# A change to a kernel

A Trainium2 kernel in raw Bass. Each change is traced through the code before it is run; then its result is given, and at the end why.

## The inputs

From the reference program:

~~~python
kernel_name = 'mk_xattn_ffn_d2_seqx_r4_6cc0a0'
~~~

The reference program's inputs, by name, type and shape:

~~~text
x: float32 [4, 512, 256]
ctx_768: float32 [4, 1024, 192]
L0_xattn_w_q: float32 [256, 1024]
L0_xattn_w_k: float32 [192, 1024]
L0_xattn_w_v: float32 [192, 1024]
L0_xattn_w_o: float32 [1024, 256]
L0_xattn_b_o: float32 [256]
L0_ffn_gate_weight: float32 [32, 256]
L0_ffn_e_score_correction_bias: float32 [32]
L0_ffn_experts_gate_up: float32 [32, 256, 256]
L0_ffn_experts_down: float32 [32, 256, 128]
L0_ffn_shared_gate_w: float32 [256, 256]
L0_ffn_shared_up_w: float32 [256, 256]
L0_ffn_shared_down_w: float32 [256, 256]
L1_xattn_Wq: float32 [256, 1024]
L1_xattn_Wk: float32 [192, 1024]
L1_xattn_Wv: float32 [192, 1024]
L1_xattn_Wo: float32 [1024, 256]
L1_xattn_bo: float32 [256]
L1_ffn_up: float32 [8, 512, 256]
L1_ffn_gate: float32 [8, 512, 256]
L1_ffn_down: float32 [8, 256, 512]
L1_ffn_router: float32 [8, 256]
L1_ffn_w_up_s: float32 [512, 256]
L1_ffn_w_gate_s: float32 [512, 256]
L1_ffn_w_down_s: float32 [256, 512]
~~~

## The kernel

This version passes the check below. Parts that the changes do not touch are left out, as marked.

~~~python
import concourse.bass as bass
from concourse import mybir
from contextlib import ExitStack
F32 = mybir.dt.float32
F32R = mybir.dt.float32r
I32 = mybir.dt.int32
ALU = mybir.AluOpType
ACT = mybir.ActivationFunctionType
AX = mybir.AxisListType
ds = bass.ds
P = 128
BATCH, SEQ, DIM = 4, 512, 256
SKV, CTXD = 1024, 192
HEADS, DH = 16, 64
TOK = BATCH * SEQ
NT = TOK // P
KD = DIM // P
HP = HEADS // 2
QT = SEQ // P
# ... lines 20 to 22 left out
BANK = 512
BLK = TOK // BANK
# ... lines 25 to 32 left out
SORTED = LAYERS[1]
TILES = NT + SORTED["experts"] - 1
HID = SORTED["per"] * P
ECOL = 2 * KD * HID + SORTED["per"] * DIM
def build(nc, x, ctx_top, ctx_bot, layer_in, out):
    stack = ExitStack()
    def scope():
        return ExitStack()
    with stack:
        def sb(where, name, shape, dt=F32):
            return where.enter_context(nc.sbuf_tensor(name, shape, dt))
        def sems(where, prefix, names):
            return {n: where.enter_context(nc.semaphore(f"{prefix}_{n}")) for n in names.split()}
        ident = sb(stack, "ident", [P, P])
        ones = sb(stack, "ones", [P, DH])
        xnT_hi = sb(stack, "xnT_hi", [P, KD, TOK], F32R)
        xnT_lo = sb(stack, "xnT_lo", [P, KD, TOK], F32R)
        xres = sb(stack, "xres", [P, NT, DIM])
        ctx_scope = stack.enter_context(scope())
        ctx_hi = sb(ctx_scope, "ctx_hi", [P, BATCH * SKV], F32R)
        ctx_lo = sb(ctx_scope, "ctx_lo", [P, BATCH * SKV], F32R)
        ctx_hl = sb(ctx_scope, "ctx_hl", [P, BATCH * SKV], F32R)
        sorted_x = nc.dram_tensor("sorted_x", (TILES * P, DIM), F32, kind="Internal").ap()
        sorted_y = nc.dram_tensor("sorted_y", (TILES * P, DIM), F32, kind="Internal").ap()
        psum = stack.enter_context(nc.psum_tensor("psum", [P, 8 * BANK], F32))
        x_tiles = x.rearrange("(t p) d -> p t d", p=P)
# ... lines 59 to 66 stand in the diff
                mean = sb(s, tag + "mean", [P, NT])
# ... lines 68 to 71 left out
                if keep is None:
                    xn, xn_groups = sb(s, tag + "xn", [P, 2, 2, DIM]), 2
# ... lines 74 to 83 stand in the diff
                    def group_bank(g):
                        return bank(g % 2).rearrange("p (k t) -> p k t", k=KD)
                    @block.sync
                    def _(sp):
                        if source is not None:
                            for half in range(2):
# ... lines 90 to 129 stand in the diff
                            pe.wait_ge(sem["id"], 3)
                        for g in range(NG):
                            pe.wait_ge(sem["xn"], g + 1)
                            if g >= 2:
                                pe.wait_ge(sem["lo"], g - 1)
# ... lines 135 to 140 left out
                    def _(dve):
# ... lines 142 to 147 left out
                        def link(ins):
                            nonlocal n
                            n += 1
                            ins.then_inc(sem["batch"], 1)
                            dve.wait_ge(sem["batch"], n)
# ... lines 153 to 176 left out
                        for g in range(NG):
                            if g + 1 < NG:
                                normalise(g + 1)
                            dve.wait_ge(sem["hi"], g + 1)
                            cols = slice(2 * g * P, 2 * (g + 1) * P)
# ... lines 182 to 197 stand in the diff
                w_split = sb(s, tag + "w_split", [P, 2, WCOL], F32R)
# ... lines 199 to 205 left out
                probs = sb(s, tag + "probs", [P, 2, KVT, SEQ])
# ... lines 207 to 213 stand in the diff
                    O, TOTAL = bank(4), bank(5)
                    PIECES = ["K0", "K1", "V0", "Q", "V1", "V2", "V3"]
                    RING = dict(K0=7, K1=6, V0=7, Q=6, V1=7, V2=6, V3=7, OUT0=6, OUT1=7, MT=6)
# ... lines 217 to 231 left out
                    def run(eng, segment):
                        segment(0, 0, first=True)
                        with eng.Fori(0, HP - 1) as hp:
                            for b in range(1, BATCH + 1):
                                segment(hp, b)
                        for b in range(1, BATCH):
                            segment(HP - 1, b, ahead=b < BATCH - 1)
# ... lines 239 to 241 left out
                        sp.dma_start(bias_sb, bias.partition_broadcast(P)).then_inc(sem["bias"], 16)
                        sp.dma_start(wo_sb[:, :], wo[0, :, :]).then_inc(sem["wo"], 16)
                        with sp.Fori(0, HP - 1) as hp:
                            sp.wait_ge(sem["wlo"], hp + 1)
# ... lines 246 to 251 left out
                    def _(pool):
# ... lines 253 to 258 left out
                        pool.wait_ge(sem["bias"], 16)
                        for t in range(NT):
                            nc.gpsimd.tensor_tensor(xres[:, t, :], xres[:, t, :], bias_sb, ALU.add).then_inc(sem["biased"], 1)
                        def accumulate(hp, b):
                            i = hp * BATCH
                            n = 0
                            for kv in range(1, KVT):
                                for h in range(2):
                                    pool.wait_ge(sem["exp"], i * 8 + (8 * b + 2 * (kv // 2) + h + 1))
                                    if kv > 1:
                                        pool.wait_ge(sem["acc"], i * (2 * KVT - 2) + ((2 * KVT - 2) * b + n - 1))
# ... lines 270 to 278 stand in the diff
                            act.wait_ge(sem["raw"], hp * 16 + 16)
                            nc.scalar.activation(w_hi, raw[:, :], ACT.Copy).then_inc(sem["whi"], 1)
                        def evacuate(piece, hp, b):
                            i, par = hp * BATCH, b % 2
                            src = bank(RING[piece])
# ... lines 284 to 295 left out
                            last.then_inc(sem["hi"], 1)
                        def max_rows(hp, b):
                            i, par = hp * BATCH, b % 2
                            act.wait_ge(sem["mt"], i + (b + 1))
                            for h in range(2):
                                nc.scalar.activation(q_lm[DH:DH + 1, par, h, :], bank(RING["MT"])[32 * h:32 * h + 1, :],
                                                     ACT.Copy, scale=-1.0).then_inc(sem["mrow"], 1)
                        def exps(hp, b, p):
                            i, h, kp = hp * BATCH, p % 2, p // 2
                            act.wait_ge(sem["qk"], i * 8 + (8 * b + p + 1))
# ... lines 306 to 317 stand in the diff
                                act.wait_ge(sem["proj"], hp * (NP * BATCH) + NP * BATCH)
# ... lines 319 to 334 stand in the diff
                        def low_parts(piece, hp, b):
                            i, par = hp * BATCH, b % 2
                            src = bank(RING[piece])
                            dve.wait_ge(sem["hi"], i * 3 + (3 * b + LOWS.index(piece) + 1))
# ... lines 339 to 348 left out
                            last.then_inc(sem["lo"], 1)
                        def values(piece, hp, b):
                            i, par, n = hp * BATCH, b % 2, VALUES.index(piece)
                            dst = v[:, par, 2 * n:2 * n + 2, :]
                            dve.wait_ge(sem["vh"], i * NV + (NV * b + n + 1))
                            nc.vector.tensor_tensor(dst, halves(piece)[:, :, 1, :], dst, ALU.add).then_inc(sem["v"], 1)
# ... lines 355 to 359 left out
                        def invert(hp, b):
                            i = hp * BATCH
                            dve.wait_ge(sem["total"], i + (b + 1))
                            nc.vector.reciprocal(inv[:, :], TOTAL).then_inc(sem["inv"], 1)
                        def normalise(hp, b):
                            i = hp * BATCH
# ... lines 366 to 380 stand in the diff
                            if not first:
                                invert(hp, b - 1)
                            for piece in PIECES:
                                if ahead:
                                    leave(piece, hp, b + 1)
                                if piece == "Q" and not first:
                                    normalise(hp, b - 1)
                            if b == BATCH - 2 and not isinstance(hp, int):
                                split_weights(hp + 1)
# ... lines 390 to 397 stand in the diff
                        for t in range(8):
                            maximum(0, 0, t)
# ... lines 400 to 407 stand in the diff
                            for n, (w, m) in enumerate(terms):
                                last = nc.tensor.matmul(dst, w, m, start=n == 0, stop=n == len(terms) - 1)
                            return last
                        def project(piece, hp, b, first=False):
                            i, batch = hp * BATCH, b % BATCH
                            dst = bank(RING[piece])
                            if piece in ("K0", "K1"):
                                if piece == "K0":
                                    if batch == 0:
                                        pe.wait_ge(sem["wlo"], hp + (b // BATCH + 1))
# ... lines 418 to 424 stand in the diff
                                last = split_product(dst, [(w_hi[:, WK[0]], ctx_hi[:, cols]), (w_hi[:, WK[0]], ctx_lo[:, cols]),
                                                           (w_lo[:, WK[0]], ctx_hi[:, cols]), (w_hi[:, WK[1]], ctx_hl[:, cols]),
                                                           (w_lo[:, WK[1]], ctx_hl[:, cols])])
                            elif piece == "Q":
                                pe.wait_ge(sem["lo"], i * 3 + (3 * b + 2))
                                rows = slice(batch * SEQ, (batch + 1) * SEQ)
# ... lines 431 to 437 left out
                                    pe.wait_ge(sem["lo"], i * 3 + (3 * b + 1))
                                elif piece == "V2":
                                    pe.wait_ge(sem["lo"], i * 3 + (3 * b + 3))
# ... lines 441 to 453 left out
                                pe.wait_ge(sem["lo"], i * 3 + (3 * b + 3))
# ... lines 455 to 484 left out
                        def pv(hp, b, kv):
                            i, par = hp * BATCH, b % 2
                            if kv == 0:
                                pe.wait_ge(sem["norm"], i + (b + 1))
# ... lines 489 to 495 left out
                                last.then_inc(sem["pv"], 1)
                        def total(hp, b):
                            i = hp * BATCH
                            pe.wait_ge(sem["acc"], i * (2 * KVT - 2) + (2 * KVT - 2) * (b + 1))
                            pe.wait_ge(sem["inv"], i + (b + 1))
                            for h in range(2):
                                last = nc.tensor.matmul(TOTAL[HEAD[h], :], ones[:, :], psums[:, h, :], start=True, stop=True)
                            last.then_inc(sem["total"], 1)
                        def output(hp, b, half, ahead=True):
                            i = hp * BATCH
                            if half == 0:
                                pe.wait_ge(sem["norm"], i + (b + 2))
                                pe.wait_ge(sem["wo"], (hp + b // BATCH) * 16 + 16)
                                if ahead:
                                    pe.wait_ge(sem["v"], i * NV + (NV * (b + 3) - 1))
                            elif ahead:
                                pe.wait_ge(sem["v"], i * NV + NV * (b + 3))
                            for n in range(2):
                                t = 2 * half + n
                                last = nc.tensor.matmul(bank(RING[f"OUT{half}"])[:, n * DIM:(n + 1) * DIM],
                                                        o_sb[:, t * P:(t + 1) * P], wo_sb[:, :], start=True, stop=True)
                            last.then_inc(sem["out"], 1)
                        def segment(hp, b, first=False, ahead=True):
                            for what in ORDER:
                                if isinstance(what, int):
                                    qk(hp, b, what)
                                elif what in PIECES:
                                    if ahead:
                                        project(what, hp, b + 1)
                                elif not first:
                                    pv(hp, b - 1, int(what[1]))
                            for t in range(8):
                                if ahead:
                                    score(hp, b + 1, t)
                                if not first and t >= 6:
                                    output(hp, b - 1, t - 6, ahead)
                                if t < KVT - LATE:
                                    pv(hp, b, t)
# ... lines 534 to 540 stand in the diff
                            project(piece, 0, 0, first=True)
# ... lines 542 to 545 left out
                        for kv in range(KVT - LATE, KVT):
# ... lines 547 to 559 stand in the diff
                top = sb(s, tag + "top", [P, NT, 8])
# ... lines 561 to 564 left out
                if place is not None:
                    slot_of, expert_of = place
                    earlier = sb(s, tag + "earlier", [P, P])
                    every = sb(s, tag + "every", [P, P])
                    index, slots, tile_expert = (sb(s, tag + n, [P, n_]) for n, n_ in
                                                 (("index", TILES), ("slots", NT), ("tile_expert", TILES)))
# ... lines 571 to 585 stand in the diff
                            nc.gpsimd.affine_select(out=earlier[:, :], in_=every[:, :], compare_op=ALU.is_gt, fill=0.0, base=0,
                                                    pattern=[[1, P]], channel_multiplier=-1).then_inc(sem["const"], 1)
# ... lines 588 to 620 stand in the diff
                            n += 1
                            ins.then_inc(sem["step"], 1)
                            dve.wait_ge(sem["step"], n)
# ... lines 624 to 643 left out
                        def sort_tokens():
                            nc.vector.memset(start[:, :, 0:1], 0.0).then_inc(sem["picked"], 1)
                            link(nc.vector.memset(index[:, :], 1.0))
                            link(nc.vector.tensor_tensor_scan(tile_expert[:, :], index[:, :], index[:, :], 0.0, ALU.mult, ALU.add))
                            link(nc.vector.tensor_scalar(index[:, :], tile_expert[:, :], -1.0, None, ALU.add))
# ... lines 649 to 655 stand in the diff
                            link(nc.vector.tensor_scalar(tiles[:, :], upto[:, :, NT - 1], 1.0 / P, None, ALU.mult))
# ... lines 657 to 666 left out
                            link(nc.vector.tensor_scalar(tiles[:, :], tiles[:, :], float(P), None, ALU.mult))
# ... lines 668 to 674 stand in the diff
                            link(nc.vector.tensor_copy(slot_of[:, :], slots[:, :]))
                        dve.wait_ge(sem["scores"], 1)
                        if G:
                            dve.wait_ge(sem["bias"], 16)
# ... lines 679 to 696 left out
                        first = cfg["shared"] * NT
# ... lines 698 to 700 left out
                        for c in range(per if place is None else 0):
                            link(nc.vector.tensor_copy(
                                weights_of[:, first:].rearrange("p (e c t) -> p c t e", c=per, t=NT)[:, c, :, :], sel[:, :, :]))
        def expert_phase(tag, chunks, packed, weights_of, xres, dispatch=None):
            with scope() as s:
                raw = sb(s, tag + "raw", [P, 2, MCOL])
                w_hi = sb(s, tag + "w_hi", [P, 2, MCOL], F32R)
                w_lo = sb(s, tag + "w_lo", [P, 2, MCOL], F32R)
                act_g = sb(s, tag + "act_g", [P, 2, BANK])
                hid = sb(s, tag + "hid", [P, 2, BANK])
                hid_hi = sb(s, tag + "hid_hi", [P, 4, BANK], F32R)
                hid_lo = sb(s, tag + "hid_lo", [P, 4, BANK], F32R)
                sem = sems(s, tag, "raw0 raw1 whi wlo gu silu mul hhi hlo down fma")
                sent = [s.enter_context(nc.semaphore(f"{tag}sent{n}")) for n in range(NT)] if dispatch else []
                UNITS = chunks * BLK
                ROUND = 2 * BLK
                ROUNDS = UNITS // ROUND
                TB = NT // BLK
                with nc.Block() as block:
                    def run(eng, unit):
                        unit(0, 0)
                        unit(0, 1)
                        with eng.Fori(0, ROUNDS - 1) as j:
                            for u in range(2, ROUND + 2):
                                unit(j, u)
                        for u in range(2, ROUND):
                            unit(ROUNDS - 1, u)
# ... lines 728 to 731 left out
                                sp.wait_ge(sem["wlo"], j * 2 + (par + 1))
# ... lines 733 to 735 left out
                    def _(pool):
                        pool.sem_inc(sem["wlo"], 2)
                        with pool.Fori(0, chunks // 2) as j:
                            for par in range(2):
                                pool.wait_ge(sem["whi"], j * 2 + (par + 1))
                                nc.gpsimd.tensor_tensor(w_lo[:, par, :], raw[:, par, :], w_hi[:, par, :], ALU.subtract)\
                                    .then_inc(sem["wlo"], 1)
                        if dispatch is not None:
                            rows, slot_of = dispatch
# ... lines 745 to 753 left out
                            nc.scalar.activation(w_hi[:, c % 2, :], raw[:, c % 2, :], ACT.Copy).then_inc(sem["whi"], 1)
# ... lines 755 to 758 left out
                                act.wait_ge(sem["down"], k + BLK * c)
                                split(j, c)
                            act.wait_ge(sem["gu"], k + (u + 1))
                            act.wait_ge(sem["mul"], k + (u + 1))
                            nc.scalar.activation(act_g[:, u % 2, :], bank(u % 2), ACT.Silu).then_inc(sem["silu"], 1)
                            act.wait_ge(sem["mul"], k + (u + 3))
                            act.wait_ge(sem["down"], k + (u + 1))
                            nc.scalar.activation(hid_hi[:, u % 4, :], hid[:, u % 2, :], ACT.Copy).then_inc(sem["hhi"], 1)
# ... lines 767 to 770 left out
                        dve.sem_inc(sem["mul"], 2)
                        dve.sem_inc(sem["fma"], 4)
                        def add(j, u):
                            k = j * ROUND
                            dve.wait_ge(sem["down"], k + (u + 5))
                            dve.wait_ge(sem["fma"], k + (u + 1))
# ... lines 777 to 782 left out
                            last.then_inc(sem["fma"], 1)
                        def unit(j, u):
                            k = j * ROUND
                            dve.wait_ge(sem["silu"], k + (u + 1))
                            nc.vector.tensor_tensor(hid[:, u % 2, :], bank(2 + u % 2), act_g[:, u % 2, :], ALU.mult)\
                                .then_inc(sem["mul"], 1)
                            if u >= 2:
                                add(j, u - 2)
                            dve.wait_ge(sem["hhi"], k + (u + 1))
                            nc.vector.tensor_tensor(hid_lo[:, u % 4, :], hid[:, u % 2, :], hid_hi[:, u % 4, :], ALU.subtract)\
                                .then_inc(sem["hlo"], 1)
# ... lines 794 to 798 left out
                        pe.sem_inc(sem["down"], 4)
# ... lines 800 to 803 left out
                                pe.wait_ge(sem["wlo"], j * 2 + (u // BLK + 3))
                            pe.wait_ge(sem["mul"], k + (u + 1))
# ... lines 806 to 813 left out
                            last.then_inc(sem["gu"], 1)
# ... lines 815 to 817 left out
                            pe.wait_ge(sem["hlo"], k + (u + 1))
                            pe.wait_ge(sem["fma"], k + (u + 3))
# ... lines 820 to 824 left out
                            last.then_inc(sem["down"], 1)
# ... lines 826 to 832 left out
        def sorted_phase(tag, weights, loaded, place, rows, xres, store):
# ... lines 834 to 837 left out
            with scope() as s:
# ... lines 839 to 848 left out
                with nc.Block() as block:
                    def there(r, u):
                        return not isinstance(r, int) or 0 <= 2 * r + u < TILES
                    def run(eng, step):
                        for u in (-1, 0, 1, 2):
                            step(0, u)
                        with eng.Fori(0, LOOP) as r:
                            for u in (3, 4):
                                step(r, u)
                        for u in range(3, TILES + 3 - 2 * LOOP):
                            step(LOOP, u)
# ... lines 860 to 894 left out
                                act.wait_ge(sem["gu"], k + (u + 2))
                                nc.scalar.activation(xsT[:, (u + 1) % 2, :], bank(5, KD * P), ACT.Copy).then_inc(sem["xcopy"], 1)
                            if there(r, u):
                                act.wait_ge(sem["gu"], k + (u + 3))
                                act.wait_ge(sem["mul"], k + (u + 1))
                                nc.scalar.activation(gated[:, u % 2, :], bank(u % 2), ACT.Silu).then_inc(sem["silu"], 1)
                            if there(r, u - 1):
                                act.wait_ge(sem["ht"], k + (u + 2))
                                act.wait_ge(sem["down"], k + u)
# ... lines 904 to 910 left out
                        dve.sem_inc(sem["mul"], 2)
# ... lines 912 to 915 left out
                                dve.wait_ge(sem["silu"], k + (u + 1))
                                dve.wait_ge(sem["ht"], k + (u + 1))
                                nc.vector.tensor_tensor(hid[:, u % 2, :], bank(2 + u % 2), gated[:, u % 2, :], ALU.mult)\
                                    .then_inc(sem["mul"], 1)
                            if there(r, u - 2):
                                dve.wait_ge(sem["down"], k + (u + 1))
# ... lines 922 to 928 left out
                    def _(pe):
# ... lines 930 to 935 left out
                        def step(r, u):
# ... lines 937 to 948 left out
                                pe.wait_ge(sem["mul"], k + (u + 1))
# ... lines 950 to 953 left out
                                last.then_inc(sem["gu"], 1)
                            if there(r, u - 1):
                                pe.wait_ge(sem["mul"], k + (u + 2))
# ... lines 957 to 961 left out
                            if there(r, u - 2):
# ... lines 963 to 968 left out
                                last.then_inc(sem["down"], 1)
                        run(pe, step)
        w = layer_in[0]
# ... lines 972 to 978 stand in the diff
            route_phase("L0r_", cfg, w["router"], w["router_bias"], weights_of)
            expert_phase("L0e_", chunks, w["experts"], weights_of, xres)
        w = layer_in[1]
        cfg = LAYERS[1]
        norm_phase("L1i_", xres)
        attention_phase("L1a_", w["attention"], w["out"], w["out_bias"], xres)
        ctx_scope.close()
        with scope() as s:
            weights_of = sb(s, "L1weights_of", [P, cfg["shared"] * NT])
            place = sb(s, "L1slot_of", [P, NT], I32), sb(s, "L1expert_of", [P, TILES], I32)
# ... lines 989 to 997 stand in the diff
# ... lines 998 to 1003 left out
        for hp in range(HP):
# ... lines 1005 to 1010 left out
    def chunk(gate, up, down):
        cols = [m[:, k * P:(k + 1) * P].T for m in (gate, up) for k in range(KD)]
        return np.concatenate(cols + [down.T], axis=1)
    def router(w):
# ... lines 1015 to 1049 left out
~~~

## The check

Each version is built for the chip and then run in the instruction-level simulator with its race detector on. The run must end, and the outputs must be finite and agree with the reference within bounds. A version can fail by a data race, a semaphore race, a deadlock, NaN or inf, wrong values, a read of memory that it has not written, or a refusal by the build. The simulator fills memory that was never written with NaN and refuses most reads of bytes that still belong to an earlier tile.

## Change 1, to the kernel above

~~~diff
--- before.py
+++ after.py
@@ -59,8 +59,9 @@
         out_tiles = out.rearrange("(t p) d -> p t d", p=P)
         def bank(n, width=BANK):
             return psum[:, n * BANK:n * BANK + width]
-        def norm_phase(tag, xres, source=None, keep=None, prefetch=None, clear=()):
+        def norm_phase(tag, xres, source=None, keep=None, wipe=None, clear=()):
             NG = NT // 2
+            STAGES = BATCH
             NCH = 2 * BATCH
             with scope() as s:
                 stats = sb(s, tag + "stats", [P, NT, 6])
@@ -74,10 +75,12 @@
                 else:
                     xn, xn_groups = keep[:, :, :].rearrange("p (g i) d -> p g i d", i=2), NG
                 if source is not None:
-                    stage = sb(s, tag + "stage", [P, 2, SKV])
+                    stage = sb(s, tag + "stage", [P, STAGES, SKV])
+                if wipe is not None:
                     zeros = sb(s, tag + "zeros", [P, DIM])
                 sem = sems(s, tag, "stat batch sqrt xn tr hi lo"
-                           + (" x0 x1 id staged0 staged1 chi clo zero cleared" if source is not None else ""))
+                           + (" x0 x1 id chi clo_top clo_rest " + " ".join(f"staged{n}" for n in range(STAGES)) if source is not None else "")
+                           + (" zero wiped" if wipe is not None else ""))
                 with nc.Block() as block:
                     def chunk(n):
                         return slice((n % BATCH) * SKV, (n % BATCH + 1) * SKV)
@@ -90,40 +93,47 @@
                                 tiles = slice(half * NG, (half + 1) * NG)
                                 sp.dma_start(xres[:, tiles, :], source[:, tiles, :]).then_inc(sem[f"x{half}"], 16)
                             for n in range(NCH):
-                                if n >= 2:
-                                    sp.wait_ge(sem["clo"], n - 1)
+                                if n >= STAGES:
+                                    sp.wait_ge(sem["clo_top"], n - STAGES + 1)
                                 src = ctx_top if n < BATCH else ctx_bot
-                                sp.dma_start(stage[:, n % 2, :], src[:, chunk(n)]).then_inc(sem[f"staged{n % 2}"], 16)
+                                sp.dma_start(stage[:, n % STAGES, :], src[:, chunk(n)]).then_inc(sem[f"staged{n % STAGES}"], 16)
+                        if wipe is not None:
                             sp.wait_ge(sem["zero"], 1)
-                            sp.dma_start(sorted_x.rearrange("(t p) d -> p t d", p=P),
-                                         zeros[:, :].unsqueeze(1).broadcast_to([P, TILES, DIM])).then_inc(sem["cleared"], 16)
-                            sp.wait_ge(sem["cleared"], 16)
+                            sp.dma_start(wipe.rearrange("(t p) d -> p t d", p=P),
+                                         zeros[:, :].unsqueeze(1).broadcast_to([P, wipe.shape[0] // P, DIM])).then_inc(sem["wiped"], 16)
+                            sp.wait_ge(sem["wiped"], 16)
                     @block.gpsimd
                     def _(pool):
                         for used in clear:
                             pool.sem_clear(used)
+                        if wipe is not None:
+                            nc.gpsimd.memset(zeros[:, :], 0.0).then_inc(sem["zero"], 1)
                         if source is not None:
                             nc.gpsimd.memset(ident[:, :], 0.0).then_inc(sem["id"], 1)
                             nc.gpsimd.memset(ones[:, :], 1.0).then_inc(sem["id"], 1)
-                            nc.gpsimd.memset(zeros[:, :], 0.0).then_inc(sem["zero"], 1)
                             pool.wait_ge(sem["id"], 2)
                             nc.gpsimd.affine_select(out=ident[:, :], in_=ident[:, :], compare_op=ALU.not_equal, fill=1.0, base=0,
                                                     pattern=[[-1, P]], channel_multiplier=1).then_inc(sem["id"], 1)
+                            for n in range(BATCH):
+                                pool.wait_ge(sem["chi"], n + 1)
+                                nc.gpsimd.tensor_tensor(ctx_lo[:, chunk(n)], stage[:, n, :], ctx_hi[:, chunk(n)], ALU.subtract)\
+                                    .then_inc(sem["clo_top"], 1)
                     @block.scalar
                     def _(act):
-                        if prefetch is not None:
-                            prefetch(act)
+                        def context(n):
+                            act.wait_ge(sem[f"staged{n % STAGES}"], 16 * (n // STAGES + 1))
+                            dst = ctx_hi if n < BATCH else ctx_hl
+                            nc.scalar.activation(dst[:, chunk(n)], stage[:, n % STAGES, :], ACT.Copy).then_inc(sem["chi"], 1)
+                        for n in range(BATCH if source is not None else 0):
+                            context(n)
                         act.wait_ge(sem["batch"], 8)
                         nc.scalar.activation(std[:, :], var[:, :], ACT.Sqrt).then_inc(sem["sqrt"], 1)
                         for g in range(NG):
                             act.wait_ge(sem["tr"], g + 1)
                             nc.scalar.activation(xnT_hi[:, :, 2 * g * P:2 * (g + 1) * P], group_bank(g), ACT.Copy)\
                                 .then_inc(sem["hi"], 1)
-                        if source is not None:
-                            for n in range(NCH):
-                                act.wait_ge(sem[f"staged{n % 2}"], 16 * (n // 2 + 1))
-                                dst = ctx_hi if n < BATCH else ctx_hl
-                                nc.scalar.activation(dst[:, chunk(n)], stage[:, n % 2, :], ACT.Copy).then_inc(sem["chi"], 1)
+                        for n in range(BATCH, NCH if source is not None else BATCH):
+                            context(n)
                     @block.tensor
                     def _(pe):
                         if source is not None:
@@ -182,16 +192,12 @@
                             nc.vector.tensor_tensor(xnT_lo[:, :, cols], group_bank(g), xnT_hi[:, :, cols], ALU.subtract)\
                                 .then_inc(sem["lo"], 1)
                         if source is not None:
-                            for n in range(NCH):
+                            for n in range(BATCH, NCH):
                                 dve.wait_ge(sem["chi"], n + 1)
-                                if n < BATCH:
-                                    nc.vector.tensor_tensor(ctx_lo[:, chunk(n)], stage[:, n % 2, :], ctx_hi[:, chunk(n)],
-                                                            ALU.subtract).then_inc(sem["clo"], 1)
-                                else:
-                                    nc.vector.tensor_tensor(ctx_hl[DH:P, chunk(n)], stage[DH:P, n % 2, :], ctx_hl[DH:P, chunk(n)],
-                                                            ALU.subtract).then_inc(sem["clo"], 1)
+                                nc.vector.tensor_tensor(ctx_hl[DH:P, chunk(n)], stage[DH:P, n % STAGES, :], ctx_hl[DH:P, chunk(n)],
+                                                        ALU.subtract).then_inc(sem["clo_rest"], 1)
         attention_sems = sems(stack, "a", "raw wo bias biased whi wlo one proj hi lo vh v score max mt mrow qk exp acc "
-                                          "total inv pv norm out added")
+                                          "total inv pv norm out ocopy added")
         def attention_phase(tag, weights, wo, bias, xres):
             with scope() as s:
                 raw = sb(s, tag + "raw", [P, WCOL])
@@ -207,7 +213,8 @@
                 psums = sb(s, tag + "psums", [P, 2, SEQ])
                 row_max = sb(s, tag + "row_max", [P, QT, P])
                 inv = sb(s, tag + "inv", [P, SEQ])
-                o_sb = sb(s, tag + "o_sb", [P, SEQ])
+                o_sb = inv
+                out_sb = sb(s, tag + "out_sb", [P, 2, 2 * DIM])
                 bias_sb = inv[:, 0:DIM]
                 sem = attention_sems
                 with nc.Block() as block:
@@ -270,9 +277,22 @@
                                     a = probs[:, h, 0, :] if kv == 1 else psums[:, h, :]
                                     nc.gpsimd.tensor_tensor(psums[:, h, :], a, probs[:, h, kv, :], ALU.add).then_inc(sem["acc"], 1)
                                     n += 1
-                        with pool.Fori(0, HP) as hp:
-                            for b in range(BATCH):
-                                accumulate(hp, b)
+                        def add_output(hp, b):
+                            o = hp * (2 * BATCH)
+                            for half in range(2):
+                                t = (b % BATCH) * QT + 2 * half
+                                rows = xres[:, t:t + 2, :].rearrange("p t d -> p (t d)")
+                                pool.wait_ge(sem["ocopy"], o + (2 * b + half + 3))
+                                pool.wait_ge(sem["added"], o + (2 * b + half + 3))
+                                nc.gpsimd.tensor_tensor(rows, out_sb[:, half, :], rows, ALU.add).then_inc(sem["added"], 1)
+                        def segment(hp, b, first=False, ahead=True):
+                            accumulate(hp, b)
+                            if not first:
+                                add_output(hp, b - 1)
+                        pool.wait_ge(sem["biased"], NT)
+                        pool.sem_inc(sem["added"], 2 * BATCH + 2)
+                        run(pool, segment)
+                        add_output(HP - 1, BATCH - 1)
                     @block.scalar
                     def _(act):
                         def split_weights(hp):
@@ -306,12 +326,20 @@
                             nc.scalar.activation(probs[:, h, 2 * kp:2 * kp + 2, :],
                                                  slot(p).rearrange("p (n q) -> p n q", n=2), ACT.Exp, scale=SCALE)\
                                 .then_inc(sem["exp"], 1)
+                        def copy_output(hp, b):
+                            o = hp * (2 * BATCH)
+                            for half in range(2):
+                                act.wait_ge(sem["out"], o + (2 * b + half + 1))
+                                act.wait_ge(sem["added"], o + (2 * b + half + 1 + 2 * BATCH))
+                                nc.scalar.activation(out_sb[:, half, :], bank(RING[f"OUT{half}"]), ACT.Copy).then_inc(sem["ocopy"], 1)
                         def segment(hp, b, first=False, ahead=True):
                             for what in ORDER:
                                 if isinstance(what, int):
                                     exps(hp, b, what)
                                 elif ahead and what in PIECES:
                                     evacuate(what, hp, b + 1)
+                            if not first:
+                                copy_output(hp, b - 1)
                             if ahead and b == BATCH - 2:
                                 if isinstance(hp, int):
                                     return max_rows(hp, b + 1)
@@ -319,16 +347,17 @@
                                 split_weights(hp + 1)
                             if ahead:
                                 max_rows(hp, b + 1)
+                        act.sem_inc(sem["ocopy"], 2)
                         split_weights(0)
                         for piece in PIECES:
                             evacuate(piece, 0, 0)
                         max_rows(0, 0)
                         run(act, segment)
+                        copy_output(HP - 1, BATCH - 1)
                     @block.vector
                     def _(dve):
                         dve.sem_inc(sem["norm"], 1)
                         dve.sem_inc(sem["inv"], 1)
-                        dve.sem_inc(sem["added"], 2)
                         def split_weights(hp):
                             dve.wait_ge(sem["whi"], hp + 1)
                             nc.vector.tensor_tensor(w_lo, raw[:, :], w_hi, ALU.subtract).then_inc(sem["wlo"], 1)
@@ -366,15 +395,6 @@
                             dve.wait_ge(sem["inv"], i + (b + 2))
                             dve.wait_ge(sem["pv"], i + (b + 1))
                             nc.vector.tensor_tensor(o_sb[:, :], O, inv[:, :], ALU.mult).then_inc(sem["norm"], 1)
-                        def add_output(hp, b, half):
-                            i = hp * BATCH
-                            dve.wait_ge(sem["out"], i * 2 + (2 * b + half + 1))
-                            if b == 0 and half == 0 and isinstance(hp, int) and hp == 0:
-                                dve.wait_ge(sem["biased"], NT)
-                            t = (b % BATCH) * QT + 2 * half
-                            rows = xres[:, t:t + 2, :].rearrange("p t d -> p (t d)")
-                            dve.wait_ge(sem["lo"], i * 3 + (3 * b + 3))
-                            nc.vector.tensor_tensor(rows, bank(RING[f"OUT{half}"]), rows, ALU.add).then_inc(sem["added"], 1)
                         def leave(piece, hp, b):
                             (values if piece in VALUES else low_parts)(piece, hp, b)
                         def segment(hp, b, first=False, ahead=True):
@@ -390,8 +410,6 @@
                             for t in range(8):
                                 if ahead:
                                     maximum(hp, b + 1, t)
-                                if not first and t >= 6:
-                                    add_output(hp, b - 1, t - 6)
                         split_weights(0)
                         for piece in PIECES:
                             leave(piece, 0, 0)
@@ -400,8 +418,6 @@
                         run(dve, segment)
                         invert(HP - 1, BATCH - 1)
                         normalise(HP - 1, BATCH - 1)
-                        for half in range(2):
-                            add_output(HP - 1, BATCH - 1, half)
                     @block.tensor
                     def _(pe):
                         def split_product(dst, terms):
@@ -418,7 +434,7 @@
                                     if not first:
                                         pe.wait_ge(sem["v"], i * NV + NV * b)
                                         if b > 1:
-                                            pe.wait_ge(sem["added"], i * 2 + 2 * (b - 1))
+                                            pe.wait_ge(sem["ocopy"], i * 2 + 2 * (b - 1))
                                 elif not first:
                                     pe.wait_ge(sem["mrow"], i * 2 + 2 * b)
                                 cols = slice(batch * SKV + half_of(piece).start, batch * SKV + half_of(piece).stop)
@@ -534,7 +550,7 @@
                             total(hp, b)
                             if ahead:
                                 if not first:
-                                    pe.wait_ge(sem["added"], hp * (2 * BATCH) + (2 * b + 1))
+                                    pe.wait_ge(sem["ocopy"], hp * (2 * BATCH) + (2 * b + 1))
                                 transpose_max(hp, b + 1)
                         pe.wait_ge(sem["one"], 5)
                         for piece in PIECES:
@@ -547,13 +563,14 @@
                             pv(HP - 1, BATCH - 1, kv)
                         for half in range(2):
                             output(HP - 1, BATCH - 1, half, ahead=False)
-        def route_phase(tag, cfg, router, bias, weights_of, place=None):
+        def route_phase(tag, cfg, router, bias, weights_of, place=None, prefetch=None):
             E, per = cfg["experts"], cfg["per"]
             G = cfg["groups"]
             with scope() as s:
                 rt = sb(s, tag + "rt", [P, KD, E])
-                rt_hi = sb(s, tag + "rt_hi", [P, KD, E], F32R)
-                rt_lo = sb(s, tag + "rt_lo", [P, KD, E], F32R)
+                rt_hi = sb(s, tag + "rt_hi", [P, KD, P], F32R)
+                rt_lo = sb(s, tag + "rt_lo", [P, KD, P], F32R)
+                logits_T = sb(s, tag + "logits_T", [E, BLK, BANK])
                 scores = sb(s, tag + "scores", [P, NT, E])
                 choice = sb(s, tag + "choice", [P, NT, E])
                 eq, gt, sel, start = (sb(s, tag + n, [P, NT, E]) for n in ("eq", "gt", "sel", "start"))
@@ -571,15 +588,19 @@
                     held, upto, over = (sb(s, tag + n, [P, E, NT]) for n in ("held", "upto", "over"))
                     tiles, end = (sb(s, tag + n, [P, E]) for n in ("tiles", "end"))
                     past = sb(s, tag + "past", [P, TILES, E])
-                sem = sems(s, tag, "rt hi lo logits scores step" + (" bias" if G else "") + (" const picked counted" if place else ""))
+                sem = sems(s, tag, "rt pad hi lo logits copied turned scores step" + (" bias" if G else "") + (" const picked counted" if place else ""))
                 with nc.Block() as block:
                     @block.sync
                     def _(sp):
                         sp.dma_start(rt[:, :, :], router).then_inc(sem["rt"], 16)
+                        if prefetch is not None:
+                            prefetch(sp)
                         if G:
                             sp.dma_start(bias_sb[:, :], bias.partition_broadcast(P)).then_inc(sem["bias"], 16)
                     @block.gpsimd
                     def _(pool):
+                        for part in (rt_hi, rt_lo):
+                            nc.gpsimd.memset(part[:, :, :].bitcast(F32), 0.0).then_inc(sem["pad"], 1)
                         if place is not None:
                             nc.gpsimd.memset(every[:, :], 1.0).then_inc(sem["const"], 1)
                             pool.wait_ge(sem["const"], 1)
@@ -588,33 +609,42 @@
                     @block.scalar
                     def _(act):
                         act.wait_ge(sem["rt"], 16)
-                        nc.scalar.activation(rt_hi[:, :, :], rt[:, :, :], ACT.Copy).then_inc(sem["hi"], 1)
-                        act.wait_ge(sem["logits"], 1)
-                        nc.scalar.activation(scores[:, :, :], bank(0, NT * E).rearrange("p (t e) -> p t e", e=E),
+                        act.wait_ge(sem["pad"], 2)
+                        nc.scalar.activation(rt_hi[:, :, 0:E], rt[:, :, :], ACT.Copy).then_inc(sem["hi"], 1)
+                        for blk in range(BLK):
+                            act.wait_ge(sem["logits"], blk + 1)
+                            nc.scalar.activation(logits_T[:, blk, :], bank(blk)[0:E, :], ACT.Copy).then_inc(sem["copied"], 1)
+                        act.wait_ge(sem["turned"], 1)
+                        nc.scalar.activation(scores[:, :, :], bank(BLK, NT * E).rearrange("p (t e) -> p t e", e=E),
                                              ACT.Sigmoid if G else ACT.Copy).then_inc(sem["scores"], 1)
                     @block.tensor
                     def _(pe):
                         pe.wait_ge(sem["lo"], 1)
-                        for t in range(NT):
-                            rows = slice(t * P, (t + 1) * P)
+                        for blk in range(BLK):
+                            rows = slice(blk * BANK, (blk + 1) * BANK)
                             n = 0
                             for k in range(KD):
-                                for a, w in ((xnT_hi, rt_hi), (xnT_lo, rt_hi), (xnT_hi, rt_lo)):
-                                    last = nc.tensor.matmul(bank(0)[:, t * E:(t + 1) * E], a[:, k, rows], w[:, k, :],
-                                                            start=n == 0, stop=n == 3 * KD - 1)
+                                for w, a in ((rt_hi, xnT_hi), (rt_hi, xnT_lo), (rt_lo, xnT_hi)):
+                                    last = nc.tensor.matmul(bank(blk), w[:, k, :], a[:, k, rows], start=n == 0, stop=n == 3 * KD - 1)
                                     n += 1
-                        last.then_inc(sem["logits"], 1)
+                            last.then_inc(sem["logits"], 1)
+                        for t in range(NT):
+                            blk, n = divmod(t, NT // BLK)
+                            pe.wait_ge(sem["copied"], blk + 1)
+                            last = nc.tensor.transpose(bank(BLK)[:, t * E:(t + 1) * E], logits_T[:, blk, n * P:(n + 1) * P],
+                                                       ident[0:E, 0:E])
+                        last.then_inc(sem["turned"], 1)
                         if place is not None:
                             pe.wait_ge(sem["const"], 2)
                             pe.wait_ge(sem["picked"], 1)
                             picked = sel[:, :, :].rearrange("p t e -> p (t e)")
-                            nc.tensor.matmul(bank(1, NT * E), earlier[:, :], picked, start=True, stop=True)
-                            nc.tensor.matmul(bank(2, NT * E), every[:, :], picked, start=True, stop=True)\
+                            nc.tensor.matmul(bank(BLK + 1, NT * E), earlier[:, :], picked, start=True, stop=True)
+                            nc.tensor.matmul(bank(BLK + 2, NT * E), every[:, :], picked, start=True, stop=True)\
                                 .then_inc(sem["counted"], 1)
                     @block.vector
                     def _(dve):
                         dve.wait_ge(sem["hi"], 1)
-                        nc.vector.tensor_tensor(rt_lo[:, :, :], rt[:, :, :], rt_hi[:, :, :], ALU.subtract).then_inc(sem["lo"], 1)
+                        nc.vector.tensor_tensor(rt_lo[:, :, 0:E], rt[:, :, :], rt_hi[:, :, 0:E], ALU.subtract).then_inc(sem["lo"], 1)
                         n = 0
                         def link(ins):
                             nonlocal n
@@ -649,7 +679,7 @@
                             link(nc.vector.memset(over[:, :, :], 1.0))
                             link(nc.vector.memset(over[:, :, 0:1], 0.0))
                             dve.wait_ge(sem["counted"], 1)
-                            link(nc.vector.tensor_copy(held[:, :, :], bank(2, NT * E).rearrange("p (t e) -> p e t", e=E)))
+                            link(nc.vector.tensor_copy(held[:, :, :], bank(BLK + 2, NT * E).rearrange("p (t e) -> p e t", e=E)))
                             link(nc.vector.tensor_tensor_scan(upto[:, :, :].rearrange("p e t -> p (e t)"),
                                                               over[:, :, :].rearrange("p e t -> p (e t)"),
                                                               held[:, :, :].rearrange("p e t -> p (e t)"), 0.0, ALU.mult, ALU.add))
@@ -668,7 +698,7 @@
                             link(nc.vector.tensor_tensor(upto[:, :, :], upto[:, :, :], held[:, :, :], ALU.subtract))
                             link(nc.vector.tensor_tensor(upto[:, :, :], upto[:, :, :],
                                                          tiles[:, :].unsqueeze(2).broadcast_to([P, E, NT]), ALU.add))
-                            link(nc.vector.tensor_tensor(gt[:, :, :], bank(1, NT * E).rearrange("p (t e) -> p t e", e=E),
+                            link(nc.vector.tensor_tensor(gt[:, :, :], bank(BLK + 1, NT * E).rearrange("p (t e) -> p t e", e=E),
                                                          upto[:, :, :].rearrange("p e t -> p t e"), ALU.add))
                             link(nc.vector.tensor_tensor(gt[:, :, :], gt[:, :, :], sel[:, :, :], ALU.mult))
                             link(nc.vector.reduce_sum(slots[:, :], gt[:, :, :], axis=AX.X))
@@ -972,7 +1002,7 @@
         cfg = LAYERS[0]
         norm_phase("n_", xres, x_tiles)
         attention_phase("L0a_", w["attention"], w["out"], w["out_bias"], xres)
-        norm_phase("L0n_", xres, clear=attention_sems.values())
+        norm_phase("L0n_", xres, wipe=sorted_x, clear=attention_sems.values())
         with scope() as s:
             chunks = cfg["experts"] * cfg["per"] + cfg["shared"]
             weights_of = sb(s, "L0weights_of", [P, chunks * NT])
@@ -989,9 +1019,9 @@
             rows = sb(s, "L1rows", [P, NT, DIM])
             weights = sb(s, "L1weights", [P, cfg["experts"], ECOL])
             loaded = s.enter_context(nc.semaphore("L1loaded"))
-            norm_phase("L1n_", xres, keep=rows, prefetch=lambda act: act.dma_start(
+            norm_phase("L1n_", xres, keep=rows)
+            route_phase("L1r_", cfg, w["router"], None, weights_of, place, lambda sp: sp.dma_start(
                 weights[:, :, :], w["sorted"].rearrange("e p c -> p e c")).then_inc(loaded, 16))
-            route_phase("L1r_", cfg, w["router"], None, weights_of, place)
             expert_phase("L1e_", cfg["shared"], w["experts"], weights_of, xres, (rows, place[0]))
             sorted_phase("L1s_", weights, loaded, place, rows, xres, out_tiles)
 def kernel(**inputs):
~~~

### Trace

1. The diff, in order.
- norm_phase: `stage` goes from 2 to `STAGES = BATCH` = 4 slots; `clo` splits into `clo_top` (Pool) and `clo_rest` (DVE); the zero fill of `sorted_x` moves under `wipe`, with semaphores `zero` and `wiped`; the context copies move to both sides of the Sqrt.
- attention buffers: `o_sb = inv`, new `out_sb` [P, 2, 512], new semaphore `ocopy`.
- Pool: runs `run(pool, segment)` and takes over `add_output`.
- ACT: new `copy_output` from PSUM banks 6 and 7 into `out_sb`.
- DVE: `add_output` and its preset of `added` removed.
- PE: two waits move from `added` to `ocopy`.
- route_phase: padded `rt_hi`/`rt_lo`, transposed logits in banks 0-3, `turned` in bank 4, counts in banks 5 and 6; the weight prefetch moves to the sync queue there.
- calls: `wipe=sorted_x` in L0n_, `prefetch` given to L1r_.

2. Does `stage` get overwritten too early? For n = 0..3 there is no wait. For n = 4, `sp.wait_ge(sem["clo_top"], 1)` needs Pool's subtraction of chunk 0, which itself waited `chi` >= 1, so ACT and Pool have both finished with slot 0. For n = 7 the wait is 4, slot 3. DVE reads slots 0..3 for n = 4..7, after `chi` n+1, and no refill follows. `ctx_lo` is written for chunks 0..3, `ctx_hl` for 4..7. This closes.

3. Is the zero fill ordered? Pool memsets `zeros`, raises `zero`; sp waits 1, sends, waits `wiped` 16. `zeros` is now allocated under the same condition as its memset. Closed.

4. Can `o_sb = inv` lose data? `normalise` multiplies O by `inv` into the same addresses, element by element. The next writer, `invert(b)`, waits `total` >= i+b+1, raised by PE's `total(b)`, which follows `output(b-1)`. The Trainium skill states that MATMULs start and complete in program order, so the reads of `o_sb` by `output(b-1)` are over. `bias_sb` lies in `inv` too: Pool waits `biased` NT before its first accumulate, and the first `total` needs `acc`. Closed.

5. Are the `added` and `ocopy` counts right? With k = 8*hp + 2*b + half, `ocopy` starts at 2 and Pool waits k+3, so copy k is done. `added` starts at 10; ACT waits k+9, so at least k-1 adds are done, including add k-2 on the same `out_sb` half. For k = 0 the wait is 9; for k = 2 it is 11, add 0. Pool's wait of k+3 on `added` means k-7 adds, so add k-8 on the same `xres` rows is done. The counts fit, and `ocopy` is in `attention_sems`, cleared in L0n_.

6. Can these waits form a cycle? In segment b ACT finishes all `exps(b)` and evacuations before `copy_output(b-1)`; PE reaches `output(b-1)` at t = 6 and 7, needing `norm`, `v` and those ACT results. Pool accumulates b before `add_output(b-1)`. `total(b)` needs only `acc` and `inv`. ACT's wait on `added` for k-2 concerns batch b-2, added in Pool's segment b-1. No cycle shows.

7. Are banks 6 and 7 free before each PE write in the loop? `project("K0", hp, b+1)` writes bank 7 and waits `ocopy` >= 2i+2b, hence 2b-2 copies, through output b-2. `transpose_max(b+1)` writes bank 6 and waits 2b+1, hence 2b-1 copies, including half 0 of b-1. Both fit. For segment (HP-1, 3), OUT1 of batch 2 follows OUT1 of batch 1: ACT copied half 1 before `max_rows(HP-1, 3)`, whose `mrow` value batch 3's later exps rest on; the printed wait covering this is indirect, since the `qk` lines are left out. That place stays open but is not needed below.

8. What of the tail? `run` ends with `segment(HP-1, 3, ahead=False)`. There PE issues `output(HP-1, 2, 0, False)` into bank 6 and `output(HP-1, 2, 1, False)` into bank 7, then `total(HP-1, 3)`. Since `ahead` is false, the block holding `pe.wait_ge(sem["ocopy"], ...)` is skipped, and no K0 projection is issued. Then come the last `pv` calls and `output(HP-1, 3, half, ahead=False)`, which writes banks 6 and 7 again. Its waits with `ahead=False` are `norm` >= 4*(HP-1)+5 and `wo`; neither names `ocopy` or `added`.

9. Does `norm` bring in ACT's read of batch 2? `normalise(HP-1, 3)` waits `inv` and `pv`; `invert(HP-1, 3)` waits `total`; `total` waits `acc` and the previous `inv`. `acc` of batch 3 comes from Pool's `accumulate(HP-1, 3)`, which runs before Pool's `add_output(HP-1, 2)`. The exps of batch 3 on ACT come before `copy_output(HP-1, 2)`. So every link ends at ACT work issued ahead of the copy, or at Pool work ahead of the add. Nothing that PE waits on follows ACT's `activation(out_sb[:, half, :], bank(RING[f"OUT{half}"]), ...)` for batch 2.

10. What closed this before? The removed DVE `add_output(HP-1, 2, half)` stood in the DVE segment, ahead of `invert(HP-1, 3)` and `normalise(HP-1, 3)`. The increment of `norm` thus came after DVE had read banks 6 and 7. Moving the read to ACT dropped that order. Lines 542 to 545 are left out; `ocopy` is a new name that unchanged lines cannot wait on. The skill page on PSUM says a TensorE write against a ScalarE read of one bank and quadrant must be guarded, the hardware not arbitrating.

11. The remaining places. Route: `pad` 2 precedes the `rt_hi` write; DVE's `rt_lo` write follows `hi`, so follows the pad; PE waits `lo`. `logits_T` is E partitions, matched by `ident[0:E, 0:E]`, and each transpose waits `copied`. Banks 0-6 are distinct. The prefetch still raises `loaded` by 16. Nothing else found.

12. Weighing: the missing order between the ACT copy of the batch-2 output and PE's batch-3 output in banks 6 and 7 is independent of timing as an ordering fault, whether or not the copy usually finishes first. The detector should report it in layer 0's attention tail, with the counts and the build otherwise sound. The forecast is a data race on PSUM.

Verdict before the run: it fails with a data race (chance of passing: 6 in 100).

### Result

The version deadlocked.

~~~text
DeadlockException: Deadlock detected!
simulate(): machine quiescent with 10 timeline(s) still parked — deadlock:
  Core 0: ACT waits for PE, PE waits for DVE, DVE waits for ACT.
  The program has branches, so an instruction said to be still to come may never run.
  Core 0: ACT is stuck at I-1118 (RegisterAlu, just before kernel.py:334): a_out (Sem123) is 2 and must be >= 3. PE I-2364 (Matmult, kernel.py:531) adds 1 on each pass of its loop, and PE is stuck in that loop at I-2523; 31 more instructions would add to it.
  Core 0: PE is stuck at I-2523 (Matmult, kernel.py:476): a_max (Sem113) is 24 and must be >= 25. DVE I-1570 (TensorReduce, kernel.py:388) adds 1 on each pass of its loop, and DVE is stuck in that loop at I-1646; 111 more instructions would add to it.
  Core 0: DVE is stuck at I-1646 (TensorTensor, kernel.py:363): a_whi (Sem104) is 1 and must be >= 2. ACT I-1140 (Activation, kernel.py:300) would add 1, but comes 7 instructions after I-1118, where ACT is stuck; 2 more instructions would add to it.
  Core 0: PL is stuck at I-562 (EventSemaphore, just before kernel.py:287): a_ocopy (Sem124) is 4 and must be >= 5. ACT I-1038 (Activation, kernel.py:334) adds 1 on each pass of its loop, and ACT is stuck in that loop at I-1118; 32 more instructions would add to it.
  Core 0: SP is stuck at I
~~~

## Trying a fix

Step 6 misses a cycle in pass hp 0, segment b 2. ACT's copy_output(0, 1) needs `out` >= 3 and has 2; that is PE's output(0, 1, 0) at t 6. PE is stuck on `max` >= 25, the first DVE maximum of batch 3 (3 * 8 + 1). DVE stands before those maxima in split_weights(1), on `whi` >= 2. ACT raises it only in its own split_weights(1), placed after the copy that the change inserted. Pool's `ocopy` >= 5 follows from this; SP's entry is cut. ACT must split first, yet copy before max_rows, whose `mt` rests on transpose_max waiting for `ocopy`. Between the two is the only place. Steps 8 to 10 also hold: the tail outputs need waits on the batch-2 copies, `ocopy` 8 * HP - 1 + half.

~~~diff
--- before.py
+++ after.py
@@ -339,11 +339,9 @@
                                 elif ahead and what in PIECES:
                                     evacuate(what, hp, b + 1)
+                            if ahead and b == BATCH - 2 and not isinstance(hp, int):
+                                act.wait_ge(sem["proj"], hp * (NP * BATCH) + NP * BATCH)
+                                split_weights(hp + 1)
                             if not first:
                                 copy_output(hp, b - 1)
-                            if ahead and b == BATCH - 2:
-                                if isinstance(hp, int):
-                                    return max_rows(hp, b + 1)
-                                act.wait_ge(sem["proj"], hp * (NP * BATCH) + NP * BATCH)
-                                split_weights(hp + 1)
                             if ahead:
                                 max_rows(hp, b + 1)
@@ -563,4 +561,5 @@
                             pv(HP - 1, BATCH - 1, kv)
                         for half in range(2):
+                            pe.wait_ge(sem["ocopy"], HP * (2 * BATCH) - 1 + half)
                             output(HP - 1, BATCH - 1, half, ahead=False)
         def route_phase(tag, cfg, router, bias, weights_of, place=None, prefetch=None):
~~~

ACT now raises `whi` after the batch-3 projections, so DVE's maxima, PE's scores and the output can proceed, and the copy follows. The last head pair skips the split as before. The tail waits count the preset of 2 plus every copy through batch 2, whose outputs PE has already issued, so they can be met. The main risk is a second fault in left-out lines or in the untested rest of the change; a pass is likely. Chance of passing: 84 in 100.

The patched version stopped with an error in the simulator.

~~~text
RuntimeError: Attempt to update semaphore #142 L1s_back14 in software dma but it must start at 0 and instead its value is 32
~~~

### A second try, on top of the first

The deadlock is gone, and a fault that it hid shows. Counting on from Sem123 and Sem124, `added` is 125 and n_ takes 126 to 142, so #142 is `staged3`. It ends at 32 after two DMAs, the value in the message. L0n_ clears only the attention semaphores. The allocator likely hands out fresh numbers up to 255, then released ones starting with 142. Phases from L0n_ to L1e_ hold 84, 143 to 226; 29 fresh numbers remain for L1s_, and `L1s_back14` is likely the first to miss out. The change added ten: one in attention, one in n_, two in L0n_ and three in each route_phase. A repair has to need fewer. Folding `pad` into `lo`, `copied` into `hi` and `turned` into `logits` saves six over both routes.

~~~diff
--- before.py
+++ after.py
@@ -588,5 +588,5 @@
                     tiles, end = (sb(s, tag + n, [P, E]) for n in ("tiles", "end"))
                     past = sb(s, tag + "past", [P, TILES, E])
-                sem = sems(s, tag, "rt pad hi lo logits copied turned scores step" + (" bias" if G else "") + (" const picked counted" if place else ""))
+                sem = sems(s, tag, "rt hi lo logits scores step" + (" bias" if G else "") + (" const picked counted" if place else ""))
                 with nc.Block() as block:
                     @block.sync
@@ -600,5 +600,5 @@
                     def _(pool):
                         for part in (rt_hi, rt_lo):
-                            nc.gpsimd.memset(part[:, :, :].bitcast(F32), 0.0).then_inc(sem["pad"], 1)
+                            nc.gpsimd.memset(part[:, :, :].bitcast(F32), 0.0).then_inc(sem["lo"], 1)
                         if place is not None:
                             nc.gpsimd.memset(every[:, :], 1.0).then_inc(sem["const"], 1)
@@ -609,15 +609,15 @@
                     def _(act):
                         act.wait_ge(sem["rt"], 16)
-                        act.wait_ge(sem["pad"], 2)
+                        act.wait_ge(sem["lo"], 2)
                         nc.scalar.activation(rt_hi[:, :, 0:E], rt[:, :, :], ACT.Copy).then_inc(sem["hi"], 1)
                         for blk in range(BLK):
                             act.wait_ge(sem["logits"], blk + 1)
-                            nc.scalar.activation(logits_T[:, blk, :], bank(blk)[0:E, :], ACT.Copy).then_inc(sem["copied"], 1)
-                        act.wait_ge(sem["turned"], 1)
+                            nc.scalar.activation(logits_T[:, blk, :], bank(blk)[0:E, :], ACT.Copy).then_inc(sem["hi"], 1)
+                        act.wait_ge(sem["logits"], BLK + 1)
                         nc.scalar.activation(scores[:, :, :], bank(BLK, NT * E).rearrange("p (t e) -> p t e", e=E),
                                              ACT.Sigmoid if G else ACT.Copy).then_inc(sem["scores"], 1)
                     @block.tensor
                     def _(pe):
-                        pe.wait_ge(sem["lo"], 1)
+                        pe.wait_ge(sem["lo"], 3)
                         for blk in range(BLK):
                             rows = slice(blk * BANK, (blk + 1) * BANK)
@@ -630,8 +630,8 @@
                         for t in range(NT):
                             blk, n = divmod(t, NT // BLK)
-                            pe.wait_ge(sem["copied"], blk + 1)
+                            pe.wait_ge(sem["hi"], blk + 2)
                             last = nc.tensor.transpose(bank(BLK)[:, t * E:(t + 1) * E], logits_T[:, blk, n * P:(n + 1) * P],
                                                        ident[0:E, 0:E])
-                        last.then_inc(sem["turned"], 1)
+                        last.then_inc(sem["logits"], 1)
                         if place is not None:
                             pe.wait_ge(sem["const"], 2)
~~~

By the recount two numbers were lacking, and six are freed, so every `back` semaphore should start fresh. In `lo`, Pool's two increments precede ACT's wait and DVE's makes three; `hi` comes from ACT alone and `logits` from PE alone, each in order, so no wait passes early. The risks are the inferred allocator order, a left-out wait on a folded name, and a later fault in sorted_phase. A pass remains the likelier outcome. Chance of passing: 83 in 100.

The patched version passed the check.

The run confirms that both reported stops are gone; the patched version was not run on a chip. The second patch gives up separate names for `pad`, `copied` and `turned`; the first puts ACT's copy of batch 1 behind the `proj` wait and the weight split. The tail waits on `ocopy` were not tested alone. The allocator's order is inferred, and the names in `L1s_` stand in left-out lines, so the account of why `L1s_back14` received a used number, and of how many fresh ones were lacking, is likely rather than shown. "ACT must split first" and "Between the two is the only place" hold only while DVE's order stands: DVE's `split_weights(hp + 1)` could instead follow its `maximum` loop (not run). "A repair has to need fewer" is false: the released numbers could instead be cleared before they are used again, as `L0n_` clears the attention semaphores (not run).

## Why change 1 failed

The deciding rule comes from code and message: an engine's waits hold its later instructions, so none may depend on work queued behind it. In the passing kernel before the change ACT's printed lines had no `out` wait, and DVE's `add_output` came after `split_weights`, at t >= 6 among the maxima.

The cycle consists of the program's own semaphore waits, so a chip should hang too (not run).

The second fault has its own rule, which the message states: a semaphore on which a software DMA (one issued from GpSimd) counts must be 0 at its first DMA use; the Trainium skill's page "DMA: Bandwidth & Descriptors" words it more widely, for a DMA's semaphore. The value 32 in the message fits a number that was used again, since the printed code clears only the attention semaphores. Before the change ten fewer names were taken, so likely no `back` semaphore fell on a used number.

The trace in hindsight. Step 6 went wrong. It states "ACT finishes all `exps(b)` and evacuations before `copy_output(b-1)`" and ends "No cycle shows". It checked what stands before the new call and not what stands after it. It took `output(b-1)` to need `norm`, `v` and ACT results, and never asked whether the seven scores before it (t = 0 to 6) need DVE's maxima.

Steps 8 to 10 found a separate missing order on banks 6 and 7 in the tail. The deadlock stopped the first run before that place, and the patched version already had the waits, so no run shows the race. Step 12 ranked it first because step 6 had cleared the cycle, so its forecast of a data race was wrong, and so was its view that the rest was sound.

Step 11 ends "Nothing else found", yet no step counted the semaphores that the change adds. Step 5 asked only whether `ocopy` is cleared. That left the nonzero start of `L1s_back14` unseen.

To carry over. When a wait on another engine is inserted into an engine's segment, list the increments that engine makes after it, and check whether the awaited instruction depends on any of them, in particular in the one trip that carries extra work such as a weight split. When a change adds semaphores, count them all against the supply, and check that a number used again starts at the value that its waits count from, which for a semaphore that a software DMA raises must be 0.
